# A change to a kernel

A Trainium2 kernel in raw Bass. Each change is traced through the code before it is run; then its result is given, and at the end why.

## The inputs

From the reference program:

~~~python
kernel_name = 'mk_adj_preln_d2_adj_r2_b6a19b'
~~~

The reference program's inputs, by name, type and shape:

~~~text
x: float32 [64, 128, 384]
adj: float32 [64, 128, 128]
L0_gnn_Wq: float32 [384, 384]
L0_gnn_Wk: float32 [384, 384]
L0_gnn_Wv: float32 [384, 384]
L0_gnn_bv: float32 [384]
L0_gnn_Wo: float32 [384, 384]
L0_gnn_bo: float32 [384]
L1_gnn_W_left: float32 [2, 384, 384]
L1_gnn_W_right: float32 [2, 384, 384]
L1_gnn_W_lin: float32 [2, 384, 384]
L1_gnn_b_lin: float32 [2, 384]
L1_gnn_ln_a: float32 [2, 384]
L1_gnn_ln_b: float32 [2, 384]
~~~

## The kernel

This version passes the check below. Parts that the changes do not touch are left out, as marked.

~~~python
from contextlib import ExitStack
import concourse.bass as bass
from concourse import mybir
ALU = mybir.AluOpType
ACT = mybir.ActivationFunctionType
F32 = mybir.dt.float32
F32R = mybir.dt.float32r
F16 = mybir.dt.float16
I32 = mybir.dt.int32
P = 128
H = 384
C = H // P
G = 2
T = G * P
NH = 12
D = H // NH
HC = P // D
DA = D + 1
HL = H + 2
L = 2
HI, LO = 0, 1
LN_EPS = 1e-5
GNN_EPS = 1e-3
SUM_EPS = 1e-10
Q_SCALE = H ** -0.5 / 2 * 8
K_SCALE = 1 / 8
TEMPER = H ** 0.5
RSQRT_MAGIC = 1597463007.0
NEWTON = 3
WQ, WK, WV, WO = range(4)
def w_left(l):
    return 4 + 3 * l
def w_right(l):
    return 5 + 3 * l
def w_lin(l):
    return 6 + 3 * l
NW = 4 + 3 * L
RINGS = {
# ... lines 39 to 46 left out
HI_JOBS = {
# ... lines 48 to 54 left out
ORDER = {
# ... lines 56 to 64 left out
        ("a_p01", 1), ("b_at", 0), ("a_p00", 1), ("a_x10", 1), ("b_n00", 0), ("a_p02", 1), ("a_x11", 1), ("a_x12", 1), ("b_n01", 0),
        ("a_p11", 1), ("b_z1", -1), ("b_n02", 0), ("a_p12", 1), ("a_ot0", 1), ("a_p10", 1), ("b_hl00", 0), ("b_e0", 0),
        ("a_xn1", 2), ("b_hl01", 0), ("a_ot1", 1), ("a_t1", 2), ("a_qk0", 2), ("a_qk1", 2), ("b_z0", 0), ("a_qk2", 2), ("a_v0", 2),
        ("b_ht", 0), ("a_xn2", 1), ("a_v1", 2), ("a_t2", 1), ("b_n10", 0), ("b_n11", 0), ("b_n12", 0), ("b_hl10", 0), ("b_e1", 0),
        ("b_hl11", 0), ("a_x00", 2), ("a_x01", 2), ("a_x02", 2), ("b_c1", 0)],
    "DVE": [
        ("a_m11", 1), ("a_p01", 1), ("a_s12", 1), ("a_p02", 1), ("gnn1_shift", -1), ("a_m12", 1), ("b_n00", 0), ("a_pv0", 1),
        ("a_pn0", 1), ("ln1_aggr", 2), ("ln1_var", 2), ("a_p11", 1), ("a_po0", 1), ("b_n01", 0), ("b_n02", 0), ("a_p12", 1),
        ("ln1_guess", 2), ("a_p10", 1), ("b_u0", 0), ("a_ot0", 1), ("b_w0", 0), ("b_y", -1), ("a_r01", 1), ("ln1_shift", 2),
        ("b_d0", 0), ("b_dh0", 0), ("a_pv1", 1), ("b_dl0", 0), ("b_hl00", 0), ("a_pn1", 1), ("a_po1", 1), ("b_hl01", 0),
        ("a_wo0", 1), ("a_ot1", 1), ("a_t1", 2), ("gnn0_stats", 0), ("gnn0_aggr", 0), ("gnn0_var", 0), ("gnn0_guess", 0),
        ("a_wo1", 1), ("ln2_stats", 1), ("ln2_aggr", 1), ("a_qk0", 2), ("ln2_var", 1), ("a_qk1", 2), ("gnn0_shift", 0),
        ("ln2_guess", 1), ("a_qk2", 2), ("ln2_shift", 1), ("b_h1a", 0), ("a_v0", 2), ("b_l1a", 0), ("b_h1b", 0), ("b_l1b", 0),
        ("b_n10", 0), ("b_n11", 0), ("a_t2", 1), ("b_n12", 0), ("b_hl10", 0), ("a_v1", 2), ("b_u1", 0), ("b_w1", 0), ("b_d1", 0),
        ("a_s00", 2), ("b_dh1", 0), ("a_s01", 2), ("a_m00", 2), ("b_dl1", 0), ("a_m01", 2), ("a_s11", 2), ("b_hl11", 0),
        ("a_s02", 2), ("a_m02", 2), ("gnn1_stats", 0), ("a_s10", 2), ("gnn1_aggr", 0), ("gnn1_var", 0), ("a_r00", 2),
        ("gnn1_guess", 0), ("a_m10", 2), ("ln1_stats", 3), ("b_at", 1), ("a_p00", 2)],
    "POOL": [
        ("ln2", 0), ("gnn1", -1), ("b_at", 0), ("b_y", -1), ("ln1", 2), ("a_xbo", 2), ("gnn0", 0)],
}
CONST_LOADS = 3 + 2 * C
AHEAD = max(ahead for steps in ORDER.values() for _, ahead in steps)
BEHIND = -min(ahead for steps in ORDER.values() for _, ahead in steps)
def build(nc, x_d, adj_d, w_d, bias_d, bo_d, lna_d, lnb_d, out_d):
    NG = x_d.shape[0] // G
    assert x_d.shape[1] == P and x_d.shape[2] == H and NG % 2 == 0
    with ExitStack() as ctx:
        def sb(name, shape, dt=F32):
            return ctx.enter_context(nc.sbuf_tensor(name, shape, dt))
        def sem(name):
            return ctx.enter_context(nc.semaphore(name))
        banks = {r: [ctx.enter_context(nc.psum_tensor(f"bank_{r}{i}", [P, 512], F32)) for i in range(n)] for r, (n, _) in RINGS.items()}
# ... lines 97 to 99 left out
        W = sb("weights", [P, NW, 2, C, H], F32R)
# ... lines 101 to 110 left out
        x_sb = sb("x_sb", [P, 2, G, H])
# ... lines 112 to 114 left out
        xn1 = qk[:, :, :, :].rearrange("p s c t -> p (s c t)").bitcast(F32).rearrange("p (g h) -> p g h", g=2 * G)[:, 0:G, :]
# ... lines 116 to 120 left out
        o_sb = sb("o_sb", [P, G, H])
        oT = sb("oT", [P, 2, C, P], F32R)
        x1 = sb("x1", [P, 2, G, H])
        rmax = sb("rmax", [P, G, NH])
        nmax = sb("nmax", [P, G, NH])
        row0 = sb("row0", [P, G, NH])
# ... lines 127 to 135 left out
        dT = sb("dT", [P, 2, G, P], F32R)
        c_sb = sb("c_sb", [P, G, H])
        mask = sb("mask", [P, G, 2, P])
        adjT = sb("adjT", [P, G, P])
        stats = {k: sb(f"stats_{k}", [P, G, 6]) for k in ("ln1", "ln2", "gnn")}
        mv = {k: sb(f"mv_{k}", [P, G, 2]) for k in ("ln1", "ln2", "gnn")}
        newton = {k: sb(f"newton_{k}", [P, 4, G]) for k in ("ln1", "ln2", "gnn")}
        inv = sb("inv", [P, G])
        three_halves = sb("three_halves", [P, G])
        shift = {k: sb(f"shift_{k}", [P, G]) for k in ("ln1", "ln2", "gnn")}
        sums = sb("sums", [P, G])
        carrier = sb("carrier", [P, 4 + G * C])
        s_wload = [sem(f"weight_in{i}") for i in range(3)]
        s_setup = sem("setup")
        s_setup_dve = sem("setup_vector")
        s_carrier = sem("carrier")
        pool_chain = {k: sem(f"pool_chain_{k}") for k in ("ln1", "ln2", "gnn")}
        s_whi, s_wlo, s_const, s_cload, s_bias, s_gconst = (sem(n) for n in ("w_hi", "w_lo", "consts", "const_load", "bias_load", "gp_consts"))
        s_xin = [sem("x_in0"), sem("x_in1")]
        s_adjin = [sem("adj_in0"), sem("adj_in1")]
        s_ln1, s_xn1, s_ln2, s_xn2, s_xbo = (sem(n) for n in ("ln1_stats", "xn1", "ln2_stats", "xn2", "x_plus_bo"))
        s_q3, s_k3 = sem("q3_in"), sem("k3_in")
        s_max, s_exp = sem("row_max"), sem("exps")
        s_stats = {k: sem(f"stats_{k}") for k in ("ln1", "ln2", "gnn")}
        s_aggr = {k: sem(f"aggr_{k}") for k in ("ln1", "ln2", "gnn")}
        s_v = {k: sem(f"v_{k}") for k in ("ln1", "ln2", "gnn")}
        s_row0, s_recip, s_rinv, s_inv = (sem(n) for n in ("row0", "sum_inverse", "negated_inverse", "gnn_scale"))
        s_var = {k: sem(f"var_{k}") for k in ("ln1", "ln2", "gnn")}
        s_newton = {k: sem(f"newton_{k}") for k in ("ln1", "ln2", "gnn")}
        s_mr, s_w, s_e, s_d, s_dhi, s_dlo = (sem(n) for n in ("mask_right", "u_sum", "exp_u", "delta", "delta_hi", "delta_lo"))
        s_lnb, s_z, s_h1hi, s_h1lo = (sem(n) for n in ("gnn_stats", "normed", "h1_hi", "h1_lo"))
        s_za, s_zb, s_y = sem("scaled"), sem("shifted"), sem("result")
        s_out = [sem("out0"), sem("out1")]
        hx_pick = work[:, 0:3 * P].rearrange("p (b q) -> p b q", b=3)
        ones_zeros = work[:, 3 * P:3 * P + 4 * G].rearrange("p (s g k) -> p s g k", s=2, g=G)
        STAGE_OF = (0, 1, 2, 0, 1, 2, 0, 1, 0, 1)
        LOAD_AFTER = {"ld_x": range(6), "a_qk2": range(6, NW)}
        SPLIT_AFTER = {"a_xn1": (0,), "ln1_shift": (0,), "a_t1": (1,), "a_qk0": (2,), "a_qk2": (3,), "a_v0": (4, 5),
                       "a_x00": range(6, NW), "a_m00": range(6, NW)}
        def staged(m):
            flat = (x1[:, :, :, :].rearrange("p k g h -> p (k g h)"),
                    pT[:, :, :, :].rearrange("p s h q -> p (s h q)").bitcast(F32),
                    prob[:, :, :, :].rearrange("p g h q -> p (g h q)"))[STAGE_OF[m]]
            return flat[:, 0:C * H].rearrange("p (c o) -> p c o", c=C)
        def load_of(m):
            return s_wload[STAGE_OF[m]], 16 * STAGE_OF[:m + 1].count(STAGE_OF[m])
        def ge(eng, s, value):
            if value <= 0:
                return
            eng.wait_ge(s, value)
        def ring(job):
            for r, (n, jobs) in RINGS.items():
                if job in jobs:
                    at = jobs.index(job)
                    return r, at % n, at // n, len(range(at % n, len(jobs), n))
        def bank(job):
            r, at, _, _ = ring(job)
            return banks[r][at]
        def full(job):
            r, at, _, _ = ring(job)
            return full_sems[r][at]
        def free(job):
            r, at, _, _ = ring(job)
            return free_sems[r][at]
        def wait_filled(eng, job, g):
            _, _, before, uses = ring(job)
            ge(eng, full(job), uses * g + before + 1)
        def wait_drained(eng, job, g):
            _, _, before, uses = ring(job)
            ge(eng, free(job), uses * g + before + 1)
        def wait_bank(eng, job, g):
            _, _, before, uses = ring(job)
            ge(eng, free(job), uses * g + before)
        def hi_sem(job):
            return hi_sems[ring(job)[0]]
        def wait_hi(eng, job, g):
            jobs = HI_JOBS[ring(job)[0]]
            ge(eng, hi_sem(job), len(jobs) * g + jobs.index(job) + 1)
        def walk(name, run):
            for first in range(-AHEAD, NG + BEHIND):
                for step, ahead in ORDER[name]:
                    g = first + ahead
                    if 0 <= g < NG:
                        run(step, g, g % 2, g // 2)
        PARTS = [(HI, HI), (HI, LO), (LO, HI)]
        block = ctx.enter_context(nc.Block())
        @block.sync
        def _(sp):
            def stack(dst, s, first, parts):
                for a in range(HC):
                    for r, part in enumerate(parts):
                        sp.dma_start(dst[D * r:D * r + D, a:NH:HC, :],
                                     qk[D * a:D * a + D, part, first:first + C, :]).then_inc(s, 16)
            def run(step, g, p, n):
                if step == "ld_x":
                    wait_drained(sp, "WO1", g - 2)
                    sp.dma_start(x_sb[:, p, :, :], x_d[g * G:(g + 1) * G, :, :].rearrange("g p h -> p g h")).then_inc(s_xin[p], 16)
                elif step == "ld_adj":
                    ge(sp, s_mr, g - 1)
                    sp.dma_start(adj_sb[:, p, :, :], adj_d[g * G:(g + 1) * G, :, :].rearrange("g p h -> p g h")).then_inc(s_adjin[p], 16)
                elif step == "a_qk1":
                    wait_drained(sp, "QK1", g)
                    stack(q3, s_q3, 0, (HI, LO, HI))
                elif step == "a_qk2":
                    wait_drained(sp, "QK2", g)
                    stack(k3, s_k3, C, (HI, HI, LO))
                elif step == "b_y":
                    ge(sp, s_y, g + 1)
                    sp.dma_start(out_d[g * G:(g + 1) * G, :, :].rearrange("g p h -> p g h"), x1[:, p, :, :]).then_inc(s_out[p], 16)
            def run_and_load(step, g, p, n):
                run(step, g, p, n)
                if g == 0:
                    for m in LOAD_AFTER.get(step, ()):
                        before = [k for k in range(m) if STAGE_OF[k] == STAGE_OF[m]]
                        if before:
                            sp.wait_ge(s_wlo, before[-1] + 1)
                        sp.dma_start(staged(m), w_d[m].rearrange("(c p) o -> p c o", p=P)).then_inc(load_of(m)[0], 16)
            walk("SP", run_and_load)
            for p in range(2):
                sp.wait_ge(s_out[p], 16 * (NG // 2))
        STACKED = 16 * 3 * HC
        @block.tensor
        def _(pe):
            def split_mm(out, pairs, first=True, last=True):
                n = 0
                for lhsT, rhs in pairs:
                    mm = pe.matmul(out, lhsT, rhs, start=(first and n == 0), stop=(last and n == len(pairs) - 1))
                    n += 1
                return mm
            def transposes(job, g, src, chunks):
                wait_bank(pe, job, g)
                for n, c in enumerate(chunks):
                    for j in range(G):
                        mm = pe.transpose(bank(job)[:, n * T + j * P:n * T + (j + 1) * P], src[:, j, c * P:(c + 1) * P], ident[:, :])
                mm.then_inc(full(job), 1)
            def need(m, g):
                if g == 0:
                    pe.wait_ge(s_wlo, m + 1)
            def project(job, g, outs, h):
                wait_bank(pe, job, g)
                need(max(m for m, _ in outs), g)
                for n, (m, o) in enumerate(outs):
                    mm = split_mm(bank(job)[:, n * T:(n + 1) * T],
                                  [(W[:, m, a, c, o * P:(o + 1) * P], h[:, b, c, :]) for c in range(C) for a, b in PARTS])
                mm.then_inc(full(job), 1)
            def rows(job, g, m, h, j, bias=None):
                wait_bank(pe, job, g)
                need(m, g)
                pairs = [(h[:, a, c, j * P:(j + 1) * P], W[:, m, b, c, :]) for c in range(C) for a, b in PARTS]
                if bias is not None:
                    pairs.append((pick[:, bias, :], bias_rows[:, :]))
                split_mm(bank(job)[:, 0:H], pairs).then_inc(full(job), 1)
# ... lines 288 to 397 left out
        def _(act):
            def split_weights(ms):
                for m in ms:
                    act.wait_ge(*load_of(m))
                    act.activation(W[:, m, HI, :, :], staged(m), ACT.Copy, scale={WQ: Q_SCALE, WK: K_SCALE}.get(m, 1.0)).then_inc(s_whi, 1)
            def hi(job, grp, out, cols, pattern=None, **kw):
                wait_filled(act, job, grp)
                src = bank(job)[:, 0:cols]
                if pattern:
                    src = src.rearrange(pattern, **kw)
                act.activation(out, src, ACT.Copy).then_inc(hi_sem(job), 1)
            def run(step, g, p, n):
                if step == "a_xn1":
                    ge(act, s_ln1, g + 1)
                    ge(act, s_q3, STACKED * g)
                    ge(act, s_k3, STACKED * g)
                    for j in range(G):
                        z = act.activation(xn1[:, j, :], x_sb[:, p, j, :], ACT.Relu, bias=shift["ln1"][:, j:j + 1], scale=newton["ln1"][:, 1, j:j + 1])
                    z.then_inc(s_xn1, 1)
                elif step == "a_t1":
                    hi("T1a", g, hA[:, HI, 0:2, :], 2 * T, "p (c t) -> p c t", c=2)
                    hi("T1b", g, hA[:, HI, 2, :], T)
                elif step[:4] == "a_qk":
                    k = int(step[4])
# ... lines 422 to 434 left out
                elif step[:4] == "a_ot":
                    j = int(step[4])
                    hi(f"OT{j}", g, oT[:, HI, :, :], H, "p (c q) -> p c q", c=C)
                elif step == "a_xn2":
                    ge(act, s_ln2, g + 1)
                    for j in range(G):
                        z = act.activation(o_sb[:, j, :], x1[:, p, j, :], ACT.Relu, bias=shift["ln2"][:, j:j + 1], scale=newton["ln2"][:, 1, j:j + 1])
                    z.then_inc(s_xn2, 1)
                elif step == "a_t2":
                    hi("T2a", g, h0[:, HI, 0:2, :], 2 * T, "p (c t) -> p c t", c=2)
                    hi("T2b", g, h0[:, HI, 2, :], T)
                elif step == "b_at":
                    hi("AT", g, adjT[:, :, :], T, "p (g i) -> p g i", g=G)
# ... lines 448 to 454 left out
                elif step[:3] == "b_e":
                    l = int(step[3])
                    ge(act, s_w, L * g + l + 1)
                    act.activation(wu, wu, ACT.Exp, scale=1 / TEMPER).then_inc(s_e, 1)
                elif step[:4] == "b_dh":
                    l = int(step[4])
                    ge(act, s_d, L * g + l + 1)
                    act.activation(dT[:, HI, :, :], wu, ACT.Copy).then_inc(s_dhi, 1)
                elif step == "b_c1":
                    ge(act, s_stats["gnn"], L * g + 2)
                    for j in range(G):
                        act.activation(c_sb[:, j, :], bank(f"C1{j}")[:, 0:H], ACT.Copy).then_inc(free(f"C1{j}"), 1)
                elif step == "b_z0":
                    ge(act, s_y, g)
                    ge(act, s_lnb, L * g + 1)
                    for j in range(G):
                        act.activation(c_sb[:, j, :], bank(f"C0{j}")[:, 0:H], ACT.Identity, bias=shift["gnn"][:, j:j + 1],
                                       scale=inv[:, j:j + 1]).then_inc(free(f"C0{j}"), 1)
                elif step == "b_z1":
                    ge(act, s_lnb, L * g + 2)
                    wait_drained(act, "C10", g)
                    wait_drained(act, "C11", g)
                    for j in range(G):
                        z = act.activation(c_sb[:, j, :], c_sb[:, j, :], ACT.Identity, bias=shift["gnn"][:, j:j + 1], scale=inv[:, j:j + 1])
                    z.then_inc(s_z, 1)
                elif step == "b_ht":
                    if g == 0:
                        act.wait_ge(s_cload, 16 * CONST_LOADS)
                    for job, chunks in (("HTa", (0, 1)), ("HTb", (2,))):
                        wait_filled(act, job, g)
                        for n, c in enumerate(chunks):
                            r = act.activation(hx[:, c, :], bank(job)[:, n * T:(n + 1) * T], ACT.Relu, bias=lnb_col[:, c:c + 1], scale=lna_col[:, c:c + 1])
                        r.then_inc(free(job), 1)
            def run_and_split(step, g, p, n):
                run(step, g, p, n)
                if g == 0:
                    split_weights(SPLIT_AFTER.get(step, ()))
            walk("ACT", run_and_split)
        @block.vector
        def _(dve):
            def split_weights(ms):
                for m in ms:
                    dve.wait_ge(s_whi, m + 1)
                    dve.scalar_tensor_tensor(out=W[:, m, LO, :, :], in0=staged(m), scalar={WQ: Q_SCALE, WK: K_SCALE}.get(m, 1.0),
                                             in1=W[:, m, HI, :, :].bitcast(F32), op0=ALU.mult, op1=ALU.subtract).then_inc(s_wlo, 1)
            def make_constants():
                dve.wait_ge(s_bias, 32)
                dve.wait_ge(s_gconst, 2)
                dve.tensor_copy(bias_rows[:, :], o_sb[:, 0, :]).then_inc(s_setup_dve, 1)
                dve.wait_ge(s_setup_dve, 1)
                dve.tensor_tensor(o_sb[32:64, 1, :], o_sb[32:64, 0, :], bias_rows[32:64, :].bitcast(F32), ALU.subtract).then_inc(s_setup_dve, 1)
                dve.wait_ge(s_setup_dve, 2)
                dve.tensor_copy(bias_rows[32:64, :], o_sb[32:64, 1, :]).then_inc(s_setup_dve, 1)
                dve.tensor_copy(pick[:, :, :], hx_pick).then_inc(s_setup_dve, 1)
                dve.tensor_copy(hl[:, :, :, H:HL], ones_zeros).then_inc(s_setup_dve, 1)
                dve.wait_ge(s_setup_dve, 5)
                dve.engine_nop().then_inc(s_const, 1)
            def take_wait(at):
                dve.memset(carrier[:, at:at + 1], 0.0).then_inc(s_carrier, 1)
            def lo(job, grp, out, hi_part, cols, pattern=None, **kw):
                wait_hi(dve, job, grp)
                src = bank(job)[:, 0:cols]
                if pattern:
                    src = src.rearrange(pattern, **kw)
                dve.tensor_tensor(out, src, hi_part if hi_part.dtype == F16 else hi_part.bitcast(F32), ALU.subtract).then_inc(free(job), 1)
            def norm(k, part, g, turn, turns, src):
                at = turns * g + turn + 1
                v, y = newton[k][:, 0, :], newton[k][:, 1, :]
                if part == "stats":
                    for j in range(G):
                        st = src(j)
                    st.then_inc(s_stats[k], 1)
                elif part == "aggr":
                    ge(dve, s_stats[k], at)
                    take_wait(("ln1", "ln2", "gnn").index(k))
                    for j in range(G):
                        ag = dve.bn_aggr(mv[k][:, j, :], stats[k][:, j, :])
                    ag.then_inc(s_aggr[k], 1)
                elif part == "var":
                    ge(dve, s_aggr[k], at)
                    op, value = (ALU.mult, H / (H - 1)) if k == "gnn" else (ALU.add, LN_EPS)
                    dve.tensor_scalar(v, mv[k][:, :, 1], value, None, op).then_inc(s_v[k], 1)
                elif part == "guess":
                    ge(dve, s_v[k], at)
                    dve.tensor_scalar(newton[k][:, 3, :], v, -0.5, None, ALU.mult)
                    dve.tensor_scalar(y.bitcast(I32), v.bitcast(I32), -0.5, RSQRT_MAGIC, ALU.mult, ALU.add).then_inc(s_var[k], 1)
                elif k != "gnn":
                    ge(dve, s_newton[k], at)
                    shifted(k, y, {"ln1": s_ln1, "ln2": s_ln2}[k])
                else:
                    ge(dve, s_newton[k], at)
                    dve.reciprocal(inv[:, :], newton[k][:, 2, :]).then_inc(s_inv, 1)
                    ge(dve, s_inv, at)
                    shifted(k, inv[:, :], s_lnb)
            def shifted(k, y, done):
                dve.scalar_tensor_tensor(out=shift[k][:, :], in0=mv[k][:, :, 0], scalar=-1.0, in1=y,
                                         op0=ALU.mult, op1=ALU.mult).then_inc(done, 1)
            def run(step, g, p, n):
                if step[:2] == "ln":
                    k, part = step.split("_")
                    if part == "stats" and k == "ln1":
                        ge(dve, s_xin[p], 16 * (n + 1))
                    elif part == "stats":
# ... lines 558 to 565 left out
                    def bank_stats(j):
                        wait_filled(dve, f"C{l}{j}", g)
                        dve.tensor_scalar(sums[:, j:j + 1], bank(f"C{l}{j}")[:, H:H + 1], SUM_EPS, GNN_EPS, ALU.add, ALU.mult)
                        return dve.bn_stats(stats["gnn"][:, j, :], bank(f"C{l}{j}")[:, 0:H])
# ... lines 570 to 579 left out
                elif step[:3] == "a_s":
# ... lines 581 to 588 left out
                    for a in range(HC):
                        h = c * HC + a
                        r = dve.tensor_tensor_reduce(prob[:, j, h, :], bank(job)[:, a * P:(a + 1) * P], adj_sb[:, p, j, :],
                                                     1.0, -3.0e38, ALU.add, ALU.max, rmax[:, j, h:h + 1])
                    r.then_inc(free(job), 1)
                elif step[:3] == "a_m":
                    j, c = int(step[3]), int(step[4])
                    wait_drained(dve, f"S{j}{c}", g)
                    hs = slice(c * HC, (c + 1) * HC)
                    dve.tensor_scalar(nmax[:, j, hs], rmax[:, j, hs], -2.0, None, ALU.mult).then_inc(s_max, 1)
                elif step[:3] == "a_p" and step[3].isdigit():
                    j, c = int(step[3]), int(step[4])
                    hs = slice(c * HC, (c + 1) * HC)
                    lo(f"P{j}{c}", g, pT[:, LO, hs, :], pT[:, HI, hs, :], HC * P, "p (h q) -> p h q", h=HC)
                elif step[:4] == "a_r0":
                    j = int(step[4])
                    dve.tensor_scalar(row0[:, j, :], rmax[:, j, :], 0.0, None, ALU.is_equal).then_inc(s_row0, 1)
                elif step[:4] in ("a_pv", "a_pn", "a_po"):
                    j = int(step[4])
                    job = f"PV{j}"
                    pv = bank(job)[:, 0:NH * DA].rearrange("p (h d) -> p h d", d=DA)
                    if step[:4] == "a_pv":
                        ge(dve, s_row0, G * g + j + 1)
                        wait_filled(dve, job, g)
                        dve.scalar_tensor_tensor(out=row0[:, j, :], in0=pv[:, :, D], scalar=float(P), in1=row0[:, j, :],
                                                 op0=ALU.is_equal, op1=ALU.mult)
                        dve.reciprocal(rinv[:, j, :], pv[:, :, D]).then_inc(s_recip, 1)
                    elif step[:4] == "a_pn":
                        ge(dve, s_recip, G * g + j + 1)
                        dve.scalar_tensor_tensor(out=rinv[:, j, :], in0=row0[:, j, :], scalar=-1.0, in1=rinv[:, j, :],
                                                 op0=ALU.add, op1=ALU.mult).then_inc(s_rinv, 1)
                    else:
                        ge(dve, s_rinv, G * g + j + 1)
                        dve.scalar_tensor_tensor(out=o_sb[:, j, :].rearrange("p (h d) -> p h d", h=NH), in0=pv[:, :, 0:D], scalar=-1.0,
                                                 in1=rinv[:, j, :].unsqueeze(2).to_broadcast([P, NH, D]),
                                                 op0=ALU.mult, op1=ALU.mult).then_inc(free(job), 1)
                elif step[:4] == "a_ot":
                    j = int(step[4])
                    lo(f"OT{j}", g, oT[:, LO, :, :], oT[:, HI, :, :], H, "p (c q) -> p c q", c=C)
                elif step[:4] == "a_wo":
# ... lines 629 to 633 left out
                    wait_filled(dve, job, g)
                    dve.tensor_tensor(x1[:, p, j, :], bank(job)[:, 0:H], x_sb[:, p, j, :], ALU.add).then_inc(free(job), 1)
                elif step == "a_t2":
                    lo("T2a", g, h0[:, LO, 0:2, :], h0[:, HI, 0:2, :], 2 * T, "p (c t) -> p c t", c=2)
                    lo("T2b", g, h0[:, LO, 2, :], h0[:, HI, 2, :], T)
                elif step == "b_at":
                    wait_hi(dve, "AT", g)
                    dve.tensor_tensor(mask[:, :, 0, :], bank("AT")[:, 0:T].rearrange("p (g i) -> p g i", g=G),
                                      upper[:, :].unsqueeze(1).to_broadcast([P, G, P]), ALU.mult).then_inc(free("AT"), 1)
                elif step[:3] == "b_n":
                    l, k = int(step[3]), int(step[4])
# ... lines 645 to 649 left out
                elif step[:3] == "b_u":
# ... lines 651 to 655 left out
                    wait_filled(dve, job, g)
                    dve.tensor_tensor(tu, bank(job)[:, :].rearrange("p (g s i) -> p g s i", g=G, s=2), mask[:, :, :, :], ALU.mult).then_inc(free(job), 1)
                elif step[:3] == "b_w":
                    l = int(step[3])
                    wait_drained(dve, f"U{l}", g)
                    dve.tensor_tensor(wu, tu[:, :, 0, :], tu[:, :, 1, :], ALU.add).then_inc(s_w, 1)
                elif step[:4] == "b_dh":
                    l = int(step[4])
# ... lines 664 to 669 left out
                elif step[:3] == "b_d":
                    l = int(step[3])
                    ge(dve, s_e, L * g + l + 1)
                    dve.tensor_tensor(wu, wu, adjT[:, :, :], ALU.mult).then_inc(s_d, 1)
                elif step == "b_y":
                    ge(dve, s_zb, g + 1)
                    dve.scalar_tensor_tensor(out=x1[:, p, :, :], in0=c_sb[:, :, :], scalar=0.0, in1=x1[:, p, :, :],
                                             op0=ALU.max, op1=ALU.add).then_inc(s_y, 1)
                elif step[:4] in ("b_h1", "b_l1"):
                    half = step[4]
                    cs = {"a": slice(0, 2), "b": slice(2, 3)}[half]
                    if step[2] == "h":
                        wait_drained(dve, "HT" + half, g)
                        dve.tensor_copy(h1[:, HI, cs, :], hx[:, cs, :]).then_inc(s_h1hi, 1)
                    else:
                        ge(dve, s_h1hi, 2 * g + "ab".index(half) + 1)
                        dve.tensor_tensor(h1[:, LO, cs, :], hx[:, cs, :], h1[:, HI, cs, :].bitcast(F32), ALU.subtract).then_inc(s_h1lo, 1)
            def run_and_split(step, g, p, n):
                run(step, g, p, n)
                if g == 0:
                    split_weights(SPLIT_AFTER.get(step, ()))
                    if step == "a_qk1":
                        make_constants()
            walk("DVE", run_and_split)
        @block.gpsimd
        def _(pool):
            pool.memset(ident[:, :], 0.0).then_inc(s_setup, 1)
            pool.memset(three_halves[:, :], 1.5).then_inc(s_setup, 1)
            pool.wait_ge(s_setup, 2)
            pool.affine_select(out=ident[:, :], in_=ident[:, :], compare_op=ALU.not_equal, fill=1.0, base=0,
                               pattern=[[-1, P]], channel_multiplier=1).then_inc(s_gconst, 1)
            def make_constants():
                pool.memset(o_sb[:, 0, :], 0.0).then_inc(s_setup, 1)
                pool.wait_ge(s_setup, 3)
                for r in (0, 32):
                    pool.dma_start(o_sb[r:r + 3, 0, :], bias_d).then_inc(s_bias, 16)
                for dst, src in ((bo_all[:, :], bo_d), (lna_all[:, :], lna_d[1]), (lnb_all[:, :], lnb_d[1])):
                    pool.dma_start(dst, src.unsqueeze(0).to_broadcast([P, H])).then_inc(s_cload, 16)
                for dst, src in ((lna_col, lna_d[0]), (lnb_col, lnb_d[0])):
                    for c in range(C):
                        pool.dma_start(dst[:, c:c + 1], src[c * P:(c + 1) * P].rearrange("(p a) -> p a", a=1)).then_inc(s_cload, 16)
                pool.memset(v2[:, HI, :, :, D:DA], 1.0).then_inc(s_setup, 1)
                pool.memset(v2[:, LO, :, :, D:DA], 0.0).then_inc(s_setup, 1)
                pool.memset(ones_zeros, 0.0).then_inc(s_setup, 1)
                pool.memset(hx_pick, 0.0).then_inc(s_setup, 1)
                pool.memset(upper[:, :], 1.0).then_inc(s_setup, 1)
                pool.memset(lower[:, :], 1.0).then_inc(s_setup, 1)
                pool.wait_ge(s_setup, 9)
                pool.memset(ones_zeros[:, HI, :, 0:1], 1.0).then_inc(s_setup, 1)
                pool.affine_select(out=upper[:, :], in_=upper[:, :], compare_op=ALU.is_ge, fill=0.0, base=0,
                                   pattern=[[-1, P]], channel_multiplier=1).then_inc(s_setup, 1)
                pool.affine_select(out=lower[:, :], in_=lower[:, :], compare_op=ALU.is_ge, fill=0.0, base=-1,
                                   pattern=[[1, P]], channel_multiplier=-1).then_inc(s_setup, 1)
                for r in (0, 32):
                    for b in range(3):
                        pool.wait_ge(s_setup, 12 + (3 * r) // 32 + b)
                        pool.affine_select(out=hx_pick[:, b, :], in_=hx_pick[:, b, :], compare_op=ALU.not_equal, fill=1.0, base=-(b + r),
                                           pattern=[[0, P]], channel_multiplier=1).then_inc(s_setup, 1)
                pool.wait_ge(s_setup, 18)
                pool.engine_nop().then_inc(s_gconst, 1)
                pool.wait_ge(s_cload, 16 * CONST_LOADS)
            place = {}
            def link(ins, k):
                place[k] = place.get(k, 0) + 1
                ins.then_inc(pool_chain[k], 1)
            def wait_links(k, before):
                pool.wait_ge(pool_chain[k], before + place[k])
            def rsqrt(k, g, turn=0):
                v, y, t, half = (newton[k][:, i, :] for i in range(4))
                gnn = k == "gnn"
                links = 4 * NEWTON + (1 if gnn else -1)
                before = links * ((L * g + turn) if gnn else g)
                place[k] = 0
                ge(pool, s_var[k], (L * g + turn if gnn else g) + 1)
                for i in range(NEWTON):
                    final = gnn and i == NEWTON - 1
                    link(pool.tensor_tensor(t, y, half, ALU.mult), k)
                    wait_links(k, before)
                    if final:
                        link(pool.tensor_tensor(v, v, y, ALU.mult), k)
                    link(pool.tensor_tensor(t, t, y, ALU.mult), k)
                    wait_links(k, before)
                    link(pool.tensor_tensor(t, t, three_halves[:, :], ALU.add), k)
                    wait_links(k, before)
                    if final:
                        link(pool.tensor_tensor(t, t, v, ALU.mult), k)
                        wait_links(k, before)
                        pool.tensor_tensor(t, t, sums[:, :], ALU.add).then_inc(s_newton[k], 1)
                    elif i == NEWTON - 1:
                        pool.tensor_tensor(y, y, t, ALU.mult).then_inc(s_newton[k], 1)
                    else:
                        link(pool.tensor_tensor(y, y, t, ALU.mult), k)
                        wait_links(k, before)
                assert place[k] == links
            def run(step, g, p, n):
                if step in ("ln1", "ln2"):
                    rsqrt(step, g)
                    if step == "ln1" and g == 0:
                        make_constants()
                elif step[:3] == "gnn":
                    rsqrt("gnn", g, int(step[3]))
                elif step == "a_xbo":
                    ge(pool, s_xn1, g + 1)
                    pool.tensor_tensor(x_sb[:, p, :, :], x_sb[:, p, :, :], bo_all[:, :].unsqueeze(1).to_broadcast([P, G, H]), ALU.add).then_inc(s_xbo, 1)
                elif step == "b_at":
                    wait_drained(pool, "AT", g)
                    if g > 0:
                        wait_drained(pool, "U1", g - 1)
                    pool.tensor_tensor(mask[:, :, 1, :], adj_sb[:, p, :, :], lower[:, :].unsqueeze(1).to_broadcast([P, G, P]), ALU.mult).then_inc(s_mr, 1)
                elif step == "b_y":
                    ge(pool, s_z, g + 1)
                    pool.tensor_tensor(c_sb[:, :, :], c_sb[:, :, :], lna_all[:, :].unsqueeze(1).to_broadcast([P, G, H]), ALU.mult).then_inc(s_za, 1)
                    ge(pool, s_za, g + 1)
                    pool.tensor_tensor(c_sb[:, :, :], c_sb[:, :, :], lnb_all[:, :].unsqueeze(1).to_broadcast([P, G, H]), ALU.add).then_inc(s_zb, 1)
            walk("POOL", run)
def kernel(x, adj, L0_gnn_Wq, L0_gnn_Wk, L0_gnn_Wv, L0_gnn_bv, L0_gnn_Wo, L0_gnn_bo, L1_gnn_W_left, L1_gnn_W_right,
# ... lines 786 to 789 left out
    def rows_of(w):
        return np.ascontiguousarray(w)
# ... lines 792 to 800 left out
    args = [nc.dram_tensor(n, a.shape, mybir.dt.from_np(a.dtype), kind="ExternalInput").ap() for n, a in arrays.items()]
    out = nc.dram_tensor("out", arrays["x"].shape, F32, kind="ExternalOutput").ap()
# ... lines 803 to 806 left out
~~~

## The check

Each version is built for the chip and then run in the instruction-level simulator with its race detector on. The run must end, and the outputs must be finite and agree with the reference within bounds. A version can fail by a data race, a semaphore race, a deadlock, NaN or inf, wrong values, a read of memory that it has not written, or a refusal by the build. The simulator fills memory that was never written with NaN and refuses most reads of bytes that still belong to an earlier tile.

## Change 1, to the kernel above

~~~diff
--- before.py
+++ after.py
@@ -25,8 +25,6 @@
 Q_SCALE = H ** -0.5 / 2 * 8
 K_SCALE = 1 / 8
 TEMPER = H ** 0.5
-RSQRT_MAGIC = 1597463007.0
-NEWTON = 3
 WQ, WK, WV, WO = range(4)
 def w_left(l):
     return 4 + 3 * l
@@ -68,17 +66,17 @@
         ("b_ht", 0), ("a_xn2", 1), ("a_v1", 2), ("a_t2", 1), ("b_n10", 0), ("b_n11", 0), ("b_n12", 0), ("b_hl10", 0), ("b_e1", 0),
         ("b_hl11", 0), ("a_x00", 2), ("a_x01", 2), ("a_x02", 2), ("b_c1", 0)],
     "DVE": [
-        ("a_m11", 1), ("a_p01", 1), ("a_s12", 1), ("a_p02", 1), ("gnn1_shift", -1), ("a_m12", 1), ("b_n00", 0), ("a_pv0", 1),
-        ("a_pn0", 1), ("ln1_aggr", 2), ("ln1_var", 2), ("a_p11", 1), ("a_po0", 1), ("b_n01", 0), ("b_n02", 0), ("a_p12", 1),
-        ("ln1_guess", 2), ("a_p10", 1), ("b_u0", 0), ("a_ot0", 1), ("b_w0", 0), ("b_y", -1), ("a_r01", 1), ("ln1_shift", 2),
+        ("a_m11", 1), ("a_p01", 1), ("a_s12", 1), ("a_p02", 1), ("a_m12", 1), ("b_n00", 0), ("a_pv0", 1),
+        ("a_pn0", 1), ("ln1_aggr", 2), ("a_p11", 1), ("a_po0", 1), ("b_n01", 0), ("b_n02", 0), ("a_p12", 1),
+        ("a_p10", 1), ("b_u0", 0), ("a_ot0", 1), ("b_w0", 0), ("b_y", -1), ("a_r01", 1),
         ("b_d0", 0), ("b_dh0", 0), ("a_pv1", 1), ("b_dl0", 0), ("b_hl00", 0), ("a_pn1", 1), ("a_po1", 1), ("b_hl01", 0),
-        ("a_wo0", 1), ("a_ot1", 1), ("a_t1", 2), ("gnn0_stats", 0), ("gnn0_aggr", 0), ("gnn0_var", 0), ("gnn0_guess", 0),
-        ("a_wo1", 1), ("ln2_stats", 1), ("ln2_aggr", 1), ("a_qk0", 2), ("ln2_var", 1), ("a_qk1", 2), ("gnn0_shift", 0),
-        ("ln2_guess", 1), ("a_qk2", 2), ("ln2_shift", 1), ("b_h1a", 0), ("a_v0", 2), ("b_l1a", 0), ("b_h1b", 0), ("b_l1b", 0),
+        ("a_wo0", 1), ("a_ot1", 1), ("a_t1", 2), ("gnn0_stats", 0), ("gnn0_aggr", 0),
+        ("a_wo1", 1), ("ln2_stats", 1), ("ln2_aggr", 1), ("a_qk0", 2), ("a_qk1", 2),
+        ("a_qk2", 2), ("b_h1a", 0), ("a_v0", 2), ("b_l1a", 0), ("b_h1b", 0), ("b_l1b", 0),
         ("b_n10", 0), ("b_n11", 0), ("a_t2", 1), ("b_n12", 0), ("b_hl10", 0), ("a_v1", 2), ("b_u1", 0), ("b_w1", 0), ("b_d1", 0),
         ("a_s00", 2), ("b_dh1", 0), ("a_s01", 2), ("a_m00", 2), ("b_dl1", 0), ("a_m01", 2), ("a_s11", 2), ("b_hl11", 0),
-        ("a_s02", 2), ("a_m02", 2), ("gnn1_stats", 0), ("a_s10", 2), ("gnn1_aggr", 0), ("gnn1_var", 0), ("a_r00", 2),
-        ("gnn1_guess", 0), ("a_m10", 2), ("ln1_stats", 3), ("b_at", 1), ("a_p00", 2)],
+        ("a_s02", 2), ("a_m02", 2), ("gnn1_stats", 0), ("a_s10", 2), ("gnn1_aggr", 0), ("a_r00", 2),
+        ("a_m10", 2), ("ln1_stats", 3), ("b_at", 1), ("a_p00", 2)],
     "POOL": [
         ("ln2", 0), ("gnn1", -1), ("b_at", 0), ("b_y", -1), ("ln1", 2), ("a_xbo", 2), ("gnn0", 0)],
 }
@@ -139,9 +137,12 @@
         adjT = sb("adjT", [P, G, P])
         stats = {k: sb(f"stats_{k}", [P, G, 6]) for k in ("ln1", "ln2", "gnn")}
         mv = {k: sb(f"mv_{k}", [P, G, 2]) for k in ("ln1", "ln2", "gnn")}
-        newton = {k: sb(f"newton_{k}", [P, 4, G]) for k in ("ln1", "ln2", "gnn")}
-        inv = sb("inv", [P, G])
-        three_halves = sb("three_halves", [P, G])
+        spread = {k: sb(f"spread_{k}", [P, G]) for k in ("ln1", "ln2", "gnn")}
+        less_mean = {k: sb(f"less_mean_{k}", [P, G]) for k in ("ln1", "ln2", "gnn")}
+        scale = {k: sb(f"scale_{k}", [P, G]) for k in ("ln1", "ln2", "gnn")}
+        minus_half = sb("minus_half", [P, G])
+        half = sb("half", [P, G])
+        minus_one = sb("minus_one", [P, G])
         shift = {k: sb(f"shift_{k}", [P, G]) for k in ("ln1", "ln2", "gnn")}
         sums = sb("sums", [P, G])
         carrier = sb("carrier", [P, 4 + G * C])
@@ -158,10 +159,7 @@
         s_max, s_exp = sem("row_max"), sem("exps")
         s_stats = {k: sem(f"stats_{k}") for k in ("ln1", "ln2", "gnn")}
         s_aggr = {k: sem(f"aggr_{k}") for k in ("ln1", "ln2", "gnn")}
-        s_v = {k: sem(f"v_{k}") for k in ("ln1", "ln2", "gnn")}
-        s_row0, s_recip, s_rinv, s_inv = (sem(n) for n in ("row0", "sum_inverse", "negated_inverse", "gnn_scale"))
-        s_var = {k: sem(f"var_{k}") for k in ("ln1", "ln2", "gnn")}
-        s_newton = {k: sem(f"newton_{k}") for k in ("ln1", "ln2", "gnn")}
+        s_row0, s_recip, s_rinv = (sem(n) for n in ("row0", "sum_inverse", "negated_inverse"))
         s_mr, s_w, s_e, s_d, s_dhi, s_dlo = (sem(n) for n in ("mask_right", "u_sum", "exp_u", "delta", "delta_hi", "delta_lo"))
         s_lnb, s_z, s_h1hi, s_h1lo = (sem(n) for n in ("gnn_stats", "normed", "h1_hi", "h1_lo"))
         s_za, s_zb, s_y = sem("scaled"), sem("shifted"), sem("result")
@@ -412,7 +410,7 @@
                     ge(act, s_q3, STACKED * g)
                     ge(act, s_k3, STACKED * g)
                     for j in range(G):
-                        z = act.activation(xn1[:, j, :], x_sb[:, p, j, :], ACT.Relu, bias=shift["ln1"][:, j:j + 1], scale=newton["ln1"][:, 1, j:j + 1])
+                        z = act.activation(xn1[:, j, :], x_sb[:, p, j, :], ACT.Relu, bias=shift["ln1"][:, j:j + 1], scale=scale["ln1"][:, j:j + 1])
                     z.then_inc(s_xn1, 1)
                 elif step == "a_t1":
                     hi("T1a", g, hA[:, HI, 0:2, :], 2 * T, "p (c t) -> p c t", c=2)
@@ -438,7 +436,7 @@
                 elif step == "a_xn2":
                     ge(act, s_ln2, g + 1)
                     for j in range(G):
-                        z = act.activation(o_sb[:, j, :], x1[:, p, j, :], ACT.Relu, bias=shift["ln2"][:, j:j + 1], scale=newton["ln2"][:, 1, j:j + 1])
+                        z = act.activation(o_sb[:, j, :], x1[:, p, j, :], ACT.Relu, bias=shift["ln2"][:, j:j + 1], scale=scale["ln2"][:, j:j + 1])
                     z.then_inc(s_xn2, 1)
                 elif step == "a_t2":
                     hi("T2a", g, h0[:, HI, 0:2, :], 2 * T, "p (c t) -> p c t", c=2)
@@ -469,13 +467,13 @@
                     ge(act, s_lnb, L * g + 1)
                     for j in range(G):
                         act.activation(c_sb[:, j, :], bank(f"C0{j}")[:, 0:H], ACT.Identity, bias=shift["gnn"][:, j:j + 1],
-                                       scale=inv[:, j:j + 1]).then_inc(free(f"C0{j}"), 1)
+                                       scale=scale["gnn"][:, j:j + 1]).then_inc(free(f"C0{j}"), 1)
                 elif step == "b_z1":
                     ge(act, s_lnb, L * g + 2)
                     wait_drained(act, "C10", g)
                     wait_drained(act, "C11", g)
                     for j in range(G):
-                        z = act.activation(c_sb[:, j, :], c_sb[:, j, :], ACT.Identity, bias=shift["gnn"][:, j:j + 1], scale=inv[:, j:j + 1])
+                        z = act.activation(c_sb[:, j, :], c_sb[:, j, :], ACT.Identity, bias=shift["gnn"][:, j:j + 1], scale=scale["gnn"][:, j:j + 1])
                     z.then_inc(s_z, 1)
                 elif step == "b_ht":
                     if g == 0:
@@ -519,36 +517,16 @@
                 dve.tensor_tensor(out, src, hi_part if hi_part.dtype == F16 else hi_part.bitcast(F32), ALU.subtract).then_inc(free(job), 1)
             def norm(k, part, g, turn, turns, src):
                 at = turns * g + turn + 1
-                v, y = newton[k][:, 0, :], newton[k][:, 1, :]
                 if part == "stats":
                     for j in range(G):
                         st = src(j)
                     st.then_inc(s_stats[k], 1)
-                elif part == "aggr":
+                else:
                     ge(dve, s_stats[k], at)
                     take_wait(("ln1", "ln2", "gnn").index(k))
                     for j in range(G):
                         ag = dve.bn_aggr(mv[k][:, j, :], stats[k][:, j, :])
                     ag.then_inc(s_aggr[k], 1)
-                elif part == "var":
-                    ge(dve, s_aggr[k], at)
-                    op, value = (ALU.mult, H / (H - 1)) if k == "gnn" else (ALU.add, LN_EPS)
-                    dve.tensor_scalar(v, mv[k][:, :, 1], value, None, op).then_inc(s_v[k], 1)
-                elif part == "guess":
-                    ge(dve, s_v[k], at)
-                    dve.tensor_scalar(newton[k][:, 3, :], v, -0.5, None, ALU.mult)
-                    dve.tensor_scalar(y.bitcast(I32), v.bitcast(I32), -0.5, RSQRT_MAGIC, ALU.mult, ALU.add).then_inc(s_var[k], 1)
-                elif k != "gnn":
-                    ge(dve, s_newton[k], at)
-                    shifted(k, y, {"ln1": s_ln1, "ln2": s_ln2}[k])
-                else:
-                    ge(dve, s_newton[k], at)
-                    dve.reciprocal(inv[:, :], newton[k][:, 2, :]).then_inc(s_inv, 1)
-                    ge(dve, s_inv, at)
-                    shifted(k, inv[:, :], s_lnb)
-            def shifted(k, y, done):
-                dve.scalar_tensor_tensor(out=shift[k][:, :], in0=mv[k][:, :, 0], scalar=-1.0, in1=y,
-                                         op0=ALU.mult, op1=ALU.mult).then_inc(done, 1)
             def run(step, g, p, n):
                 if step[:2] == "ln":
                     k, part = step.split("_")
@@ -694,13 +672,14 @@
         @block.gpsimd
         def _(pool):
             pool.memset(ident[:, :], 0.0).then_inc(s_setup, 1)
-            pool.memset(three_halves[:, :], 1.5).then_inc(s_setup, 1)
-            pool.wait_ge(s_setup, 2)
+            for tile, value in ((minus_half, -0.5), (half, 0.5), (minus_one, -1.0)):
+                pool.memset(tile[:, :], value).then_inc(s_setup, 1)
+            pool.wait_ge(s_setup, 4)
             pool.affine_select(out=ident[:, :], in_=ident[:, :], compare_op=ALU.not_equal, fill=1.0, base=0,
                                pattern=[[-1, P]], channel_multiplier=1).then_inc(s_gconst, 1)
             def make_constants():
                 pool.memset(o_sb[:, 0, :], 0.0).then_inc(s_setup, 1)
-                pool.wait_ge(s_setup, 3)
+                pool.wait_ge(s_setup, 5)
                 for r in (0, 32):
                     pool.dma_start(o_sb[r:r + 3, 0, :], bias_d).then_inc(s_bias, 16)
                 for dst, src in ((bo_all[:, :], bo_d), (lna_all[:, :], lna_d[1]), (lnb_all[:, :], lnb_d[1])):
@@ -714,7 +693,7 @@
                 pool.memset(hx_pick, 0.0).then_inc(s_setup, 1)
                 pool.memset(upper[:, :], 1.0).then_inc(s_setup, 1)
                 pool.memset(lower[:, :], 1.0).then_inc(s_setup, 1)
-                pool.wait_ge(s_setup, 9)
+                pool.wait_ge(s_setup, 11)
                 pool.memset(ones_zeros[:, HI, :, 0:1], 1.0).then_inc(s_setup, 1)
                 pool.affine_select(out=upper[:, :], in_=upper[:, :], compare_op=ALU.is_ge, fill=0.0, base=0,
                                    pattern=[[-1, P]], channel_multiplier=1).then_inc(s_setup, 1)
@@ -722,52 +701,41 @@
                                    pattern=[[1, P]], channel_multiplier=-1).then_inc(s_setup, 1)
                 for r in (0, 32):
                     for b in range(3):
-                        pool.wait_ge(s_setup, 12 + (3 * r) // 32 + b)
+                        pool.wait_ge(s_setup, 14 + (3 * r) // 32 + b)
                         pool.affine_select(out=hx_pick[:, b, :], in_=hx_pick[:, b, :], compare_op=ALU.not_equal, fill=1.0, base=-(b + r),
                                            pattern=[[0, P]], channel_multiplier=1).then_inc(s_setup, 1)
-                pool.wait_ge(s_setup, 18)
+                pool.wait_ge(s_setup, 20)
                 pool.engine_nop().then_inc(s_gconst, 1)
                 pool.wait_ge(s_cload, 16 * CONST_LOADS)
-            place = {}
-            def link(ins, k):
-                place[k] = place.get(k, 0) + 1
-                ins.then_inc(pool_chain[k], 1)
-            def wait_links(k, before):
-                pool.wait_ge(pool_chain[k], before + place[k])
-            def rsqrt(k, g, turn=0):
-                v, y, t, half = (newton[k][:, i, :] for i in range(4))
-                gnn = k == "gnn"
-                links = 4 * NEWTON + (1 if gnn else -1)
-                before = links * ((L * g + turn) if gnn else g)
-                place[k] = 0
-                ge(pool, s_var[k], (L * g + turn if gnn else g) + 1)
-                for i in range(NEWTON):
-                    final = gnn and i == NEWTON - 1
-                    link(pool.tensor_tensor(t, y, half, ALU.mult), k)
-                    wait_links(k, before)
-                    if final:
-                        link(pool.tensor_tensor(v, v, y, ALU.mult), k)
-                    link(pool.tensor_tensor(t, t, y, ALU.mult), k)
-                    wait_links(k, before)
-                    link(pool.tensor_tensor(t, t, three_halves[:, :], ALU.add), k)
-                    wait_links(k, before)
-                    if final:
-                        link(pool.tensor_tensor(t, t, v, ALU.mult), k)
-                        wait_links(k, before)
-                        pool.tensor_tensor(t, t, sums[:, :], ALU.add).then_inc(s_newton[k], 1)
-                    elif i == NEWTON - 1:
-                        pool.tensor_tensor(y, y, t, ALU.mult).then_inc(s_newton[k], 1)
-                    else:
-                        link(pool.tensor_tensor(y, y, t, ALU.mult), k)
-                        wait_links(k, before)
-                assert place[k] == links
+            def rsqrt(k, g):
+                ge(pool, s_aggr[k], g + 1)
+                pool.tensor_scalar(less_mean[k][:, :], mv[k][:, :, 0], -1.0, None, ALU.mult)
+                pool.tensor_scalar(spread[k][:, :], mv[k][:, :, 1], LN_EPS, None, ALU.add).then_inc(pool_chain[k], 1)
+                pool.wait_ge(pool_chain[k], 2 * g + 1)
+                pool.tensor_tensor(scale[k][:, :], spread[k][:, :], minus_half[:, :], ALU.pow).then_inc(pool_chain[k], 1)
+                pool.wait_ge(pool_chain[k], 2 * g + 2)
+                pool.tensor_tensor(shift[k][:, :], less_mean[k][:, :], scale[k][:, :], ALU.mult).then_inc({"ln1": s_ln1, "ln2": s_ln2}[k], 1)
+            def gnn_scale(g, l):
+                t = L * g + l
+                links = pool_chain["gnn"]
+                ge(pool, s_aggr["gnn"], t + 1)
+                pool.tensor_scalar(less_mean["gnn"][:, :], mv["gnn"][:, :, 0], -1.0, None, ALU.mult)
+                pool.tensor_scalar(spread["gnn"][:, :], mv["gnn"][:, :, 1], H / (H - 1), None, ALU.mult).then_inc(links, 1)
+                pool.wait_ge(links, 4 * t + 1)
+                pool.tensor_tensor(spread["gnn"][:, :], spread["gnn"][:, :], half[:, :], ALU.pow).then_inc(links, 1)
+                pool.wait_ge(links, 4 * t + 2)
+                pool.tensor_tensor(spread["gnn"][:, :], spread["gnn"][:, :], sums[:, :], ALU.add).then_inc(links, 1)
+                pool.wait_ge(links, 4 * t + 3)
+                pool.tensor_tensor(scale["gnn"][:, :], spread["gnn"][:, :], minus_one[:, :], ALU.pow).then_inc(links, 1)
+                pool.wait_ge(links, 4 * t + 4)
+                pool.tensor_tensor(shift["gnn"][:, :], less_mean["gnn"][:, :], scale["gnn"][:, :], ALU.mult).then_inc(s_lnb, 1)
             def run(step, g, p, n):
                 if step in ("ln1", "ln2"):
                     rsqrt(step, g)
                     if step == "ln1" and g == 0:
                         make_constants()
                 elif step[:3] == "gnn":
-                    rsqrt("gnn", g, int(step[3]))
+                    gnn_scale(g, int(step[3]))
                 elif step == "a_xbo":
                     ge(pool, s_xn1, g + 1)
                     pool.tensor_tensor(x_sb[:, p, :, :], x_sb[:, p, :, :], bo_all[:, :].unsqueeze(1).to_broadcast([P, G, H]), ALU.add).then_inc(s_xbo, 1)
~~~

### Trace

1. The diff, in order.
   - Constants: `RSQRT_MAGIC` and `NEWTON` are dropped.
   - `ORDER["DVE"]`: every `*_var`, `*_guess` and `*_shift` step goes: `ln1_var/guess/shift`, `ln2_var/guess/shift`, `gnn0_...`, `gnn1_...`.
   - Tiles: `newton`, `inv`, `three_halves` out; `spread`, `less_mean`, `scale`, `minus_half`, `half`, `minus_one` in, all [P, G].
   - Semaphores: `s_v`, `s_inv`, `s_var`, `s_newton` out.
   - ACT `a_xn1`, `a_xn2`, `b_z0`, `b_z1`: the scale operand becomes `scale[k][:, j:j + 1]`.
   - DVE `norm`: only stats and aggr remain; `shifted` is gone.
   - Pool setup: two more memsets, so the `s_setup` constants move by 2.
   - Pool `rsqrt`, new `gnn_scale`: they wait on `s_aggr`, use `pool_chain`, and increment `s_ln1`, `s_ln2`, `s_lnb`.

2. `s_setup` counts. Memset of `ident` gives 1, three small tiles give 4, and `wait_ge(s_setup, 4)` matches. The memset of `o_sb` gives 5, matching the wait for 5. Six memsets give 11, matching. Three more instructions give 14. For r=0 the waits are 14, 15, 16; for r=32, `(3 * r) // 32` is 3, so 17, 18, 19. The total is 20, as waited. `s_gconst` still reaches 2. The counts are consistent.

3. Chain counts on Pool. `rsqrt` makes two `pool_chain` increments per group and waits for 2g+1 and 2g+2: 1, 2 at g=0; 3, 4 at g=1. `gnn_scale` makes four per turn and waits for 4t+1 to 4t+4: t=0 gives 1..4, t=1 gives 5..8. These match. The `less_mean` write carries no increment; the following `spread` write does. The Trainium skill's GPSIMD page says a core starts N+1 as it finishes its share of N, and an instruction completes only when all eight cores are done, so the counted completion of the later write covers the earlier one. Each core also reads only its own partitions here.

4. Arithmetic and operands. LN: `spread = var + LN_EPS`, power -0.5, shift = -mean times scale. GNN: sqrt of var*H/(H-1), plus `sums`, power -1. Both equal the old formulas. All operands are SBUF, so Pool's ban on PSUM is respected. Whether Pool's tensor_tensor takes `ALU.pow` the Trainium skill does not say; that stays a small open risk. The local `half = step[4]` in DVE's `run` does not shadow the closure seen by `gnn_scale`.

5. Can DVE overwrite `mv` while Pool reads it, now that DVE's `*_shift` wait is gone? For ln1, aggr of g+1 comes one pass after DVE's `a_t1` of g, whose `wait_hi` follows ACT's `a_xn1`, which follows `s_ln1`. For ln2, `a_t2` plays that part through `s_ln2`. For gnn, `b_h1a` waits `wait_drained(dve, "HTa", g)`; ACT's `b_ht` comes after its `b_z0`, which waits `s_lnb`; `gnn1_stats` is after `b_h1a`. From gnn1 to the next gnn0, DVE's `b_y` waits `s_zb`, behind `s_z` and `s_lnb`. `mv` and `sums` are ordered.

6. Can Pool overwrite `scale` or `shift` under an ACT read? Pool starts on `s_aggr`, which by step 5 follows DVE waits that lie behind those ACT reads. Closed by the same lines.

7. What else hung on the removed DVE steps? The walk for DVE is `run_and_split`, which after each step at g=0 does `split_weights(SPLIT_AFTER.get(step, ()))`. The table reads `SPLIT_AFTER = {"a_xn1": (0,), "ln1_shift": (0,), "a_t1": (1,), "a_qk0": (2,), "a_qk2": (3,), "a_v0": (4, 5), ...}`. Does any hunk touch it? The semaphore hunk ends near `s_za`, the next begins in ACT's `a_xn1`; the table is unchanged. DVE used the key `"ln1_shift"` for weight 0; ACT uses `"a_xn1"`. Is `"a_xn1"` a DVE step as well? The DVE list holds no `a_xn1`, and now no `ln1_shift`. So DVE never runs `split_weights((0,))`.

8. The consequence for data. The only printed writer of `W[:, m, LO, :, :]` is DVE's `scalar_tensor_tensor`. With m=0 skipped, `W[:, 0, LO, :, :]` is written by nobody; `W` is its own tile and no printed line fills it beforehand.

9. The consequence for `s_wlo`. DVE's splits at g=0 are now 1; 2; 3; 4, 5; and 6 to 9, and each adds 1. After `a_t1` the value is 1, after `a_qk0` it is 2, after `a_qk2` 3, after `a_v0` 5, and the splits after `a_m00`, if DVE reaches them, make it 9. The final value is at most 9 instead of 10.

10. Does PE stop before it reads weight 0's low part? `need(m, g)` waits for `m + 1`. The PE steps that call `project` are left out; the six Q/K chunks at two per job put WQ alone in QK0 as the likely layout, so `need(0, 0)` waits for 1. DVE reaches 1 through weight 1's split after `a_t1`, which waits `s_whi` at 2, and ACT gives that after its own `a_t1`. If a job takes both WQ and WK, it waits for 2. Under the likely layout QK0 passes the wait with the wrong increment, and `PARTS` includes (LO, HI), so PE reads `W[:, 0, LO, c, ...]`: memory that was never written, filled with NaN.

11. Later effects. QK1 with WK waits for 2, given after DVE's `a_qk0`, so the run goes on past the first read. V waits for 3, given after `a_qk2`. SP's loads: weight 3 waits for `s_wlo` 1, weight 9 for 8; the first is met. Any PE use of weight 9 (`w_lin(1)`) at g=0 waits for 10 while the value ends at 9 at most, so a hang would follow by layer 1 at the latest, later than the QK0 read. The NaN from QK0 would also reach Q and the scores meanwhile.

12. Weighing. The Pool rewrite itself holds in counts, values and ordering. The fault is the lost weight split: the table key `"ln1_shift"` no longer names a DVE step. First met is PE's read of the unwritten low half of WQ in the first Q projection, on every schedule under the likely layout; NaN downstream is its symptom, and a hang on `s_wlo` comes after it. The forecast is a failure by a read of never-written memory.

Verdict before the run: it reads memory that it has not written, or goes out of bounds (chance of passing: 3 in 100).

### Result

The version read memory that it had not written, or went out of bounds.

~~~text
RuntimeError: Attempt to read data for sbuf tensor weights (id: 6) accessed memory that's uninitialized
~~~

## Trying a fix

Steps 7 and 8 found this: the uninitialized part of `weights` is `W[:, 0, LO, :, :]`, its split lost with `ln1_shift`. A repair needs a surviving DVE-only key before `a_t1`, keeping `s_wlo` in weight order; `ln1_aggr` leaves the split where it effectively was.

~~~diff
--- before.py
+++ after.py
@@ -169,5 +169,5 @@
         STAGE_OF = (0, 1, 2, 0, 1, 2, 0, 1, 0, 1)
         LOAD_AFTER = {"ld_x": range(6), "a_qk2": range(6, NW)}
-        SPLIT_AFTER = {"a_xn1": (0,), "ln1_shift": (0,), "a_t1": (1,), "a_qk0": (2,), "a_qk2": (3,), "a_v0": (4, 5),
+        SPLIT_AFTER = {"a_xn1": (0,), "ln1_aggr": (0,), "a_t1": (1,), "a_qk0": (2,), "a_qk2": (3,), "a_v0": (4, 5),
                        "a_x00": range(6, NW), "a_m00": range(6, NW)}
         def staged(m):
~~~

DVE again splits weight 0 before weight 1, so `s_wlo` ends at 10 and every count names its weight. Its wait for `s_whi` at 1 needs ACT's `a_xn1`, which needs Pool's `ln1`, which needs only the `s_aggr` increment already issued: no cycle. Remaining risks are the accuracy of `ALU.pow` and the GNN path on Pool, where a race or wrong value could still have been hidden. Chance of passing: 90 in 100.

The patched version passed the check.

The run confirms that DVE's restored split supplies the missing data and that the Pool rewrite passes the check; the patched version was not run on a chip. The patch cures the fault and gives up no part of the change. Between `ln1_aggr` and the former `ln1_shift`, DVE has no other step with g == 0, so the order of its splits is as before. The printed code shows no other table with a deleted step name.

## Why change 1 failed

The rule comes from the check: a matmul's SBUF operands, as here, may not be read before they are written. Before the change, DVE's `ln1_shift` ran ahead of `a_t1`, so weight 0's increment came first and a count on `s_wlo` also named the weight. `need` tests only that count; with one split gone, weight 1's increment meets a wait for 1.

By the code a chip is harmed too: the low half would be whatever SBUF held, and a wait on `s_wlo` would likely hang (not run).

The trace in hindsight. The forecast of the trace was right, and by the real cause. Step 7 decided it. Two remarks missed: step 11 has the run go on past the first read, and step 12 calls NaN downstream the symptom, but the run stopped at the read itself.

Step 10's job layout is a guess over left-out PE lines, and step 11's wait for 10 rests on them as well. That second fault, a wait left unmet, is gone from the patched version, where the count reaches 10. Step 4's open doubt about `ALU.pow` on Pool is settled for the build and simulator, since the patched version keeps those instructions; a chip is not shown.

To carry over. When a change deletes steps from an engine's order list, search every table keyed by step name for the deleted names, per engine. A wait on a count of increments will not reveal the lost work if a later item's increment can meet it.
